# A change to a kernel

A Trainium2 kernel in raw Bass for eight cores. Each change is traced through the code before it is run; then its result is given, and at the end why.

## The inputs

From the reference program:

~~~python
kernel_name = 'mk_prb_d1_jaxref_2048_498bf7'
def setup_inputs(seed: int = 0):
    np.random.seed(seed)
    _w = jnp.asarray
    def _L0_attn_setup():
        import jax, jax.numpy as jnp
        import numpy as np
        H = 16
        KVH = 4
        G = H // KVH
        HD = 128
        D = 2048
        BASE = 10000.0
        def _rope(x, cos, sin):
            half = HD // 2
            x1, x2 = (x[..., :half], x[..., half:])
            return jnp.concatenate([x1 * cos - x2 * sin, x1 * sin + x2 * cos], axis=-1)
        key = jax.random.key(seed)
        ks = jax.random.split(key, 5)
        B, S = (2, 2048)
        x = jax.random.normal(ks[0], (B, S, D), dtype=jnp.float32)
        Wq = jax.random.normal(ks[1], (D, H * HD), dtype=jnp.float32) * 0.02
        Wk = jax.random.normal(ks[2], (D, KVH * HD), dtype=jnp.float32) * 0.02
        Wv = jax.random.normal(ks[3], (D, KVH * HD), dtype=jnp.float32) * 0.02
        Wo = jax.random.normal(ks[4], (H * HD, D), dtype=jnp.float32) * 0.02
        return {'x': x, 'Wq': Wq, 'Wk': Wk, 'Wv': Wv, 'Wo': Wo}
    _L0_attn_in = _L0_attn_setup()
    def _L0_ffn_setup():
        import jax, jax.numpy as jnp
        import numpy as np
        HIDDEN = 2048
        INTER = 8192
        MOE_INTER = 1024
        N_ROUTED = 8
        NUM_LOCAL = 8
        TOP_K = 2
        B, S = (4, 2048)
        def _mlp(x, gw, uw, dw):
            g = x @ gw.T
            u = x @ uw.T
            return g * jax.nn.sigmoid(g) * u @ dw.T
        key = jax.random.key(seed)
        ks = jax.random.split(key, 8)
        std = 0.02
        return {'hidden_states': jax.random.normal(ks[0], (B, S, HIDDEN), jnp.float32), 'router_weight': jax.random.normal(ks[1], (N_ROUTED, HIDDEN), jnp.float32) * std, 'sh_gate': jax.random.normal(ks[2], (INTER, HIDDEN), jnp.float32) * std, 'sh_up': jax.random.normal(ks[3], (INTER, HIDDEN), jnp.float32) * std, 'sh_down': jax.random.normal(ks[4], (HIDDEN, INTER), jnp.float32) * std, 'r_gate': jax.random.normal(ks[5], (MOE_INTER, HIDDEN), jnp.float32) * std, 'r_up': jax.random.normal(ks[6], (MOE_INTER, HIDDEN), jnp.float32) * std, 'r_down': jax.random.normal(ks[7], (HIDDEN, MOE_INTER), jnp.float32) * std}
    _L0_ffn_in = _L0_ffn_setup()
    _d = {
        "L0_attn_x": _L0_attn_in["x"],
        "L0_attn_Wq": _L0_attn_in["Wq"],
        "L0_attn_Wk": _L0_attn_in["Wk"],
        "L0_attn_Wv": _L0_attn_in["Wv"],
        "L0_attn_Wo": _L0_attn_in["Wo"],
        "L0_ffn_router_weight": _L0_ffn_in["router_weight"],
        "L0_ffn_sh_gate": _L0_ffn_in["sh_gate"],
        "L0_ffn_sh_up": _L0_ffn_in["sh_up"],
        "L0_ffn_sh_down": _L0_ffn_in["sh_down"],
        "L0_ffn_r_gate": _L0_ffn_in["r_gate"],
        "L0_ffn_r_up": _L0_ffn_in["r_up"],
        "L0_ffn_r_down": _L0_ffn_in["r_down"],
    }
    _x0 = _d["L0_attn_x"]
    _d["L0_attn_x"] = jax.random.normal(jax.random.fold_in(jax.random.key(seed), 1), (2, 8192, 2048), dtype=_x0.dtype)
    del _x0
    return _d
~~~

## The kernel

This version passes the check below. Parts that the changes do not touch are left out, as marked.

~~~python
import math
import numpy as np
import ml_dtypes
import concourse.bass as bass
import concourse.mybir as mybir
from concourse.bass_utils import run_bass_kernel_spmd
from concourse.alu_op_type import AluOpType
from contextlib import ExitStack
F32 = mybir.dt.float32
BF16 = mybir.dt.bfloat16
AF = mybir.ActivationFunctionType
AX = mybir.AxisListType.X
MUL, ADD, SUB = AluOpType.mult, AluOpType.add, AluOpType.subtract
EQ = AluOpType.is_equal
S = 8192
D = 2048
NO = S // 4
NCH = D // 128
NG = S // 512
NB = NO // 512
NSH, NRT = 64, 8
NK = NSH + NRT
NDC = NK + 16
PIECES = ((0, 32), (32, 64), (64, NDC))
NP = NK * NB
GU = 32 * NP
DOWN = 16 * NDC
QUADS = NDC // 8
NSLOTS = 15
FREE = 7
SCALE = 1.0 / math.sqrt(128.0)
ESHIFT = -20.0
def view(ap, extra, dims):
    return bass.AP(ap.tensor, ap.offset + extra,
                   [list(ap.ap[0])] + [list(d) for d in dims])
def attention_steps():
    out = []
    for blk in range(NB):
        for h in range(16):
            for kg in range(4 * blk + 4):
                for half in range(2):
                    out.append((16 * blk + h, blk, h, kg, half, max(-1, kg - 4 * blk)))
    return out
def build():
    nc = bass.Bass("TRN2", target_bir_lowering=False)
    def dram(name, shape, dt, kind):
        return nc.dram_tensor(name, shape, dt, kind=kind).ap()
    xb = dram("xb", [S, D], F32, "ExternalInput")
# ... lines 49 to 51 left out
    wq = dram("wq", [16, 128, D], F32, "ExternalInput")
    wgu = dram("wgu", [NK, 128, 2 * D], F32, "ExternalInput")
    wdo = dram("wdo", [16, 128, NDC * 128], F32, "ExternalInput")
    rw = dram("rw", [128, NCH * 8], F32, "ExternalInput")
    tabk = dram("tabk", [NG, 128, 1024], F32, "ExternalInput")
    tabq = dram("tabq", [NB, 128, 1024], F32, "ExternalInput")
    maskt = dram("maskt", [128, 512], BF16, "ExternalInput")
    ident = dram("ident", [128, 128], BF16, "ExternalInput")
    yt = dram("yt", [D, NO], F32, "ExternalOutput")
    wdo_b = dram("wdo_b", [16, 128, NDC * 128], BF16, "Internal")
    kv_d = dram("kv_d", [4, 128, NG, 1024], BF16, "Internal")
    q_d = dram("q_d", [NB * 16, 128, 512], BF16, "Internal")
    xn_d = dram("xn_d", [NB, 128, NCH, 512], BF16, "Internal")
    act_d = dram("act_d", [NB, 128, NDC, 512], BF16, "Internal")
    steps = attention_steps()
    NS = len(steps)
    NU = 16 * NB
    first = [s == 0 or steps[s - 1][0] != steps[s][0] for s in range(NS)]
    last = [s == NS - 1 or steps[s + 1][0] != steps[s][0] for s in range(NS)]
    end_of = [s for s in range(NS) if last[s]]
    RATE = (GU + NB * DOWN) * 0.88 / NS
    NSLOT = NS + 2
    spos = [int((s + 1) * RATE) for s in range(NSLOT + 2)]
    masks_to = []
    for s in range(NS):
        masks_to.append((masks_to[-1] if s else 0) + (steps[s][5] >= 0))
    NRING, NKVR, NQR = 4, 6, 3
    def gate_end(n):
        return 32 * n + 16
    def up_end(n):
        return 32 * n + 32
    def down_end(j):
        return GU + NDC * (j + 1)
    def tile_end(w):
        if w < NK:
            return up_end(NB * w + NB - 1)
        j, p = divmod(w - NK, 3)
        return down_end(j) - NDC + PIECES[p][1]
    NTILES = NK + 48 * NB
    def products(j, i):
        blk, d = divmod(j, 16)
        if d < 15:
            return (45 + QUADS) * blk + 3 * d + 1 + [q for q in range(3) if PIECES[q][0] <= i][-1]
        return (45 + QUADS) * blk + 46 + i // 8
    def tile_used(e, w):
        if w < NK:
            e.wait_ge(s_u, NB * (w + 1))
        else:
            j, p = divmod(w - NK, 3)
            e.wait_ge(s_dn, products(j, PIECES[p][1] - 1))
    with ExitStack() as top:
        def sem(name):
            return top.enter_context(nc.semaphore(name))
        def sems(name, n):
            return [sem(f"{name}{i}") for i in range(n)]
        s_const, s_msk = sem("ident_in"), sem("mask_in")
        s_set = sem("const_set")
        s_wk, s_wv = sems("wk_in", 4), sems("wv_in", 4)
        s_prep = sems("prep", 4)
        s_x = sems("x_in", 5)
        s_st, s_ag, s_sq = sem("ln_stats"), sem("ln_aggr"), sem("ln_sqrt")
        s_rc, s_nb, s_norm = sem("ln_rcp"), sem("ln_bias"), sem("ln_norm")
        s_xt, s_xev = sem("xt_done"), sem("xt_evac")
        s_tab = sems("tab_in", 2)
        s_k, s_v = sem("k_mm"), sem("v_mm")
        s_r1, s_rope, s_vc = sem("rope_parts"), sem("rope_done"), sem("v_copy")
        s_kvst = sems("kv_store", 2)
        s_xnst = sems("xn_store", 2)
        s_xq = sems("xq_in", NB)
        s_wq = sems("wq_in", 2)
        s_tq = sems("tabq_in", NB)
        s_q, s_qr1, s_qrope = sem("q_mm"), sem("qrope_parts"), sem("qrope_done")
        s_qst = sems("q_store", 3)
        s_rwi, s_rwc = sem("rw_in"), sem("rw_cast")
        s_rt, s_rs, s_re = sem("router_mm"), sem("router_step"), sem("router_exp")
        s_cw, s_dg = sem("comb_weight"), sem("comb_diag")
        s_cbm, s_cb = sem("comb_mm"), sem("comb_done")
        s_wg, s_wd = sems("gate_up_in", NRING), sems("down_in", NRING)
        s_u, s_dn = sem("up_mm"), sem("products_mm")
        s_kv = sems("kvc_in", NKVR)
        s_qi = sems("q_in", NQR)
        s_s, s_exp, s_mk, s_sum = sem("score_mm"), sem("exp_done"), sem("masked"), sem("summed")
        s_pv, s_f, s_hi, s_hl = sem("pv_mm"), sem("folded"), sem("sum_hi"), sem("sum_hilo")
        s_l, s_ri, s_nm = sem("rowsum_mm"), sem("rowsum_rcp"), sem("attn_norm")
        s_ast = sems("attn_store", 2)
        s_aost = sems("act_store", NB)
        s_in = sems("chunks_in", NSLOTS)
# ... lines 139 to 143 left out
        two = top.enter_context(nc.psum_tensor("bank01", [128, 1024], F32)).ap()
        b32 = [two[:, 0:512], two[:, 512:1024]]
        b32 += [top.enter_context(nc.psum_tensor(f"bank{i}", [128, 512], F32)).ap()
# ... lines 147 to 154 left out
        def put(name, cols, dt, at=None):
            size = cols * (4 if dt is F32 else 2)
            where = cursor[0] if at is None else at[0]
            where = (where + 31) // 32 * 32
            assert where + size <= 229344, (name, where + size)
            if at is None:
                cursor[0] = where + size
            else:
                at[0] = where + size
            return nc.alloc_sbuf_tensor_at(name, [128, cols], dt, offset=where).ap()
        idb = put("idb", 128, BF16)
        ones_b = put("ones_b", 128, BF16)
        ones_f = put("ones_f", 128, F32)
        msk = put("msk", 512, BF16)
        c_shift = put("c_shift", 1, F32)
        c_eps = put("c_eps", 1, F32)
        comb = put("comb", 4 * NB, F32)
        combB = [put(f"combB{i}", 512, F32) for i in range(NB)]
        ring_at = [cursor[0]]
        ring = [put(f"ring{i}", 4096, BF16) for i in range(NRING)]
        tab_at = [cursor[0]]
        kvr = [put(f"kvr{i}", 1024, BF16) for i in range(NKVR)]
        qt = [put(f"qt{i}", 512, BF16) for i in range(NQR)]
        tokens = cursor[0]
        xn = [put(f"xn{i}", NCH * 512, BF16) for i in range(NB)]
        shared = cursor[0]
        wkb = put("wkb", NCH * 512, BF16, ring_at)
        wvb = put("wvb", NCH * 512, BF16, ring_at)
        at0 = [tokens]
        xbuf = [put(f"xbuf{i}", D, F32, at0) for i in range(5)]
        xnt = [put(f"xnt{i}", D, BF16, at0) for i in range(4)]
        assert at0[0] <= shared
        tab = [put(f"tab{i}", 1024, F32, tab_at) for i in range(2)]
        at1 = [shared]
        xnfm = [put(f"xnfm{i}", NCH * 512, BF16, at1) for i in range(2)]
        kvt = [put(f"kvt{i}", 4096, BF16, at1) for i in range(2)]
        t1 = put("t1", 512, F32, at1)
        t2 = put("t2", 512, F32, at1)
        stt = [put(f"stt{i}", 24, F32, at1) for i in range(4)]
        mvb = [put(f"mvb{i}", 2, F32, at1) for i in range(4)]
        rstd = [put(f"rstd{i}", 1, F32, at1) for i in range(4)]
        nbias = [put(f"nbias{i}", 1, F32, at1) for i in range(4)]
        wqt = [put(f"wqt{i}", D, BF16, at1) for i in range(2)]
        tq = [put(f"tq{i}", 1024, F32, at1) for i in range(NB)]
        qst = [put(f"qst{i}", 512, BF16, at1) for i in range(3)]
        rwf = put("rwf", NCH * 8, F32, at1)
        rwb = put("rwb", NCH * 8, BF16, at1)
        lgs = put("lgs", 32, F32, at1)
        eqv = put("eqv", 32, F32, at1)
# ... lines 204 to 227 left out
        def pair(ap, a):
            c0 = 128 * max(a, 0)
            return view(ap, c0, [(512, 2), (1, 512 - c0)])
        def stage2_done(e):
            e.wait_ge(s_qrope, 16 * NB)
            e.wait_ge(s_cb, NB)
            for i in range(3):
                e.wait_ge(s_qst[i], 16 * len(range(i, 16 * NB, 3)))
        block = top.enter_context(nc.Block())
        @block.gpsimd
        def _(e):
            for t in range(4):
                e.wait_ge(s_x[t], 16)
                e.dma_start(out=wkb[:, D * t:D * t + D], in_=wk[t]).then_inc(s_wk[t], 16)
            for t in range(4):
                e.dma_start(out=wvb[:, D * t:D * t + D],
                            in_=wv[:, D * t:D * t + D]).then_inc(s_wv[t], 16)
            def load_tile(w):
                if w >= NRING:
                    tile_used(e, w - NRING)
                e.dma_start(out=ring[w % NRING][:, :], in_=wgu[w]).then_inc(s_wg[w % NRING], 16)
            for h in range(16):
                if h >= 2:
                    e.wait_ge(s_q, NB * (h - 1))
                else:
                    e.wait_ge(s_norm, 4 * NG - 8)
                e.dma_start(out=wqt[h % 2][:, :], in_=wq[h]).then_inc(s_wq[h % 2], 16)
                if h in (3, 6, 9, 12):
                    load_tile(h // 3 - 1)
            for w in range(4, NK):
                load_tile(w)
                i = w - 4
                if i < 48:
                    d, (lo_c, hi_c) = i // 3, PIECES[i % 3]
                    if i >= 4:
                        e.wait_ge(s_prep[i % 4], 16 * (i // 4))
                    e.dma_start(out=wdo_b[d][:, lo_c * 128:hi_c * 128],
                                in_=wdo[d][:, lo_c * 128:hi_c * 128]
                                ).then_inc(s_prep[i % 4], 16)
        @block.sync
        def _(e):
            def load_x(n):
                if n < 4 * NG:
                    if n >= 5:
                        e.wait_ge(s_norm, n - 4)
                    e.dma_start(out=xbuf[n % 5][:, :],
                                in_=xb[n * 128:(n + 1) * 128, :]).then_inc(s_x[n % 5], 16)
            def load_tab(g):
                if g < NG:
                    if g >= 2:
                        e.wait_ge(s_rope, 4 * (g - 1))
                    e.dma_start(out=tab[g % 2][:, :], in_=tabk[g]).then_inc(s_tab[g % 2], 16)
            load_x(0)
            e.dma_start(out=idb[:, :], in_=ident).then_inc(s_const, 16)
            for n in range(1, 5):
                load_x(n)
            load_tab(0)
            for n in range(5, 12):
                load_x(n)
            def load_own_tokens():
                e.wait_ge(s_norm, 4 * NG)
                e.wait_ge(s_xnst[0], 16 * (NG // 2))
                e.wait_ge(s_xnst[1], 16 * (NG // 2))
                for blk in range(NB):
                    if blk == 2:
                        e.wait_ge(s_xt, 4 * NG)
                    e.dma_start(out=xn[blk][:, :],
                                in_=xn_d[blk].rearrange("p c t -> p (c t)")).then_inc(s_xq[blk], 16)
                for blk in range(NB):
                    e.dma_start(out=tq[blk][:, :], in_=tabq[blk]).then_inc(s_tq[blk], 16)
            for g in range(NG):
                load_tab(g + 1)
                e.wait_ge(s_xev, 4 * g + 1)
# ... lines 301 to 303 left out
                for n in range(4 * g + 12, 4 * g + 16):
                    load_x(n)
                if g == NG - 1:
                    load_own_tokens()
                e.wait_ge(s_rope, 4 * (g + 1))
# ... lines 309 to 312 left out
            def load_kv(c):
                _, _, h, kg, _, _ = steps[2 * c]
                if c >= NKVR:
                    e.wait_ge(s_pv, 2 * (c - NKVR) + 2)
                e.dma_start(out=kvr[c % NKVR][:, :],
                            in_=kv_d[h // 4][:, kg, :]).then_inc(s_kv[c % NKVR], 16)
            def load_q(u):
                if u >= NQR:
                    e.wait_ge(s_s, end_of[u - NQR] + 1)
                e.dma_start(out=qt[u % NQR][:, :], in_=q_d[u]).then_inc(s_qi[u % NQR], 16)
            e.dma_start(out=rwf[:, :], in_=rw).then_inc(s_rwi, 16)
            e.dma_start(out=msk[:, :], in_=maskt).then_inc(s_msk, 16)
            e.wait_ge(s_kvst[0], 16 * (NG // 2))
            e.wait_ge(s_kvst[1], 16 * (NG // 2))
            for c in range(NKVR):
                load_kv(c)
            for n in range(16 * NB):
                h, blk = n // NB, n % NB
                e.wait_ge(s_qrope, n + 1)
                e.dma_start(out=q_d[16 * blk + h], in_=qst[n % 3][:, :]).then_inc(s_qst[n % 3], 16)
                if n >= 20 and n % 4 == 0 and n // 4 - 5 < NQR:
                    u = n // 4 - 5
                    e.wait_ge(s_qst[NB * u % 3], 16 * (NB * u // 3 + 1))
                    load_q(u)
            todo = []
            for w in range(NK, NTILES):
                todo.append((tile_end(w - NRING), "w", w))
            chunk_steps = [s for s in range(NS) if steps[s][4] == 0]
            for c in range(NKVR, NS // 2):
                todo.append((spos[chunk_steps[c - NKVR] + 2] + 1, "kv", c))
            for u in range(NQR, NU):
                todo.append((spos[end_of[u - NQR]] + 1, "q", u))
            for u in range(NU):
                todo.append((spos[end_of[u] + 3] + 4, "ast", u))
            for n in range(NP):
                todo.append((up_end(n) + 8, "ao", n))
            for i in range(QUADS * NB):
                blk, q = i // QUADS, i % QUADS
                if 8 * q < NK:
                    ready = up_end(NB * (8 * q + 7) + blk) + 40
                else:
                    ready = spos[end_of[16 * blk + 8 * (q - NK // 8) + 7] + 3] + 30
                if i < FREE:
                    free = 0
                elif i < NSLOTS:
                    free = up_end(NP - NB + (i - FREE) // 2)
                else:
                    old = i - NSLOTS
                    free = down_end(16 * (old // QUADS) + 15) - NDC + 8 * (old % QUADS) + 8
                todo.append((max(ready, free), "chunks", i))
            for j in range(16 * NB):
                todo.append((down_end(j - 3) + 3 if j >= 3 else GU + 10, "xr", j))
                todo.append((down_end(j) + 4, "y", j))
            stage2_done(e)
            for _, kind, i in sorted(todo):
                if kind == "w":
                    j, p = divmod(i - NK, 3)
                    d, (lo_c, hi_c) = j % 16, PIECES[p]
                    tile_used(e, i - NRING)
                    if j < 16:
                        t = i - NK
                        e.wait_ge(s_prep[t % 4], 16 * (t // 4 + 1))
                    e.dma_start(out=ring[i % NRING][:, 0:(hi_c - lo_c) * 128],
                                in_=wdo_b[d][:, lo_c * 128:hi_c * 128]
                                ).then_inc(s_wd[i % NRING], 16)
                elif kind == "kv":
                    load_kv(i)
                elif kind == "q":
                    load_q(i)
                elif kind == "ast":
                    e.wait_ge(s_nm, i + 1)
                    e.dma_start(out=act_d[i // 16][:, NK + i % 16, :],
                                in_=ast[i % 2][:, :]).then_inc(s_ast[i % 2], 16)
                elif kind == "ao":
# ... lines 387 to 390 left out
                elif kind == "chunks":
                    blk, q = i // QUADS, i % QUADS
                    if 8 * q < NK:
                        e.wait_ge(s_aost[blk], 16 * (8 * q + 8))
                    else:
                        done = 16 * blk + 8 * (q - NK // 8) + 8
                        e.wait_ge(s_ast[0], 8 * done)
                        e.wait_ge(s_ast[1], 8 * done)
                    if FREE <= i < NSLOTS:
                        e.wait_ge(s_u, NP - NB + (i - FREE) // 2 + 1)
                    elif i >= NSLOTS:
                        old, q8 = divmod(i - NSLOTS, QUADS)
                        e.wait_ge(s_dn, products(16 * old + 15, 8 * q8 + 7))
                    e.dma_start(out=slots[i % NSLOTS][:, :],
                                in_=act_d[blk][:, 8 * q:8 * q + 8, :].rearrange("p c t -> p (c t)")
                                ).then_inc(s_in[i % NSLOTS], 16)
                elif kind == "xr":
                    blk, d = i // 16, i % 16
                    if i == 0:
                        for b in range(NB):
                            e.wait_ge(s_aost[b], 16 * NK)
                    if i >= 3:
                        e.wait_ge(s_ev, i - 2)
                    e.dma_start(out=xr[i % 3][:, :],
                                in_=xot[d * 128:(d + 1) * 128, blk * 512:(blk + 1) * 512]
                                ).then_inc(s_xr[i % 3], 16)
                else:
                    blk, d = i // 16, i % 16
                    e.wait_ge(s_ev, i + 1)
                    e.dma_start(out=yt[d * 128:(d + 1) * 128, blk * 512:(blk + 1) * 512],
                                in_=outb[i % 3][:, :]).then_inc(s_y[i % 3], 16)
            for i in range(3):
                e.wait_ge(s_y[i], 16 * len(range(i, 16 * NB, 3)))
        @block.tensor
        def _(e):
            def transposes(n):
                e.wait_ge(s_norm, n + 1)
                if n >= 2:
                    e.wait_ge(s_xev, n - 1)
                for c in range(NCH):
                    tr = e.transpose(ptx[n % 2][c // 8][:, 128 * (c % 8):128 * (c % 8) + 128],
                                     xnt[n % 4][:, 128 * c:128 * c + 128], idb[:, :])
                tr.then_inc(s_xt, 1)
            e.wait_ge(s_const, 16)
            for n in range(4):
                transposes(n)
            def keys(i):
                g, t = i // 4, i % 4
                if t == 0:
                    e.wait_ge(s_xev, 4 * (g + 1))
                if g == 0:
                    e.wait_ge(s_wk[t], 16)
                if i >= 2:
                    e.wait_ge(s_rope, i - 1)
                for c in range(NCH):
                    mm = e.matmul(pk[i % 2], wkb[:, D * t + 128 * c:D * t + 128 * c + 128],
                                  xnfm[g % 2][:, 512 * c:512 * c + 512],
                                  start=(c == 0), stop=(c == NCH - 1))
                mm.then_inc(s_k, 1)
            def vals(i):
                g, t = i // 4, i % 4
                if i >= 2:
                    e.wait_ge(s_vc, i - 1)
                for c in range(NCH):
                    if i == 0 and c % 4 == 0:
                        e.wait_ge(s_wv[c // 4], 16)
                    mm = e.matmul(pv[i % 2],
                                  xnfm[g % 2][:, 512 * c + 128 * t:512 * c + 128 * t + 128],
                                  wvb[:, 512 * c:512 * c + 512],
                                  start=(c == 0), stop=(c == NCH - 1))
                mm.then_inc(s_v, 1)
            for i in range(4):
                keys(i)
                transposes(i + 4)
            for i in range(4):
                vals(i)
            for i in range(4, 4 * NG):
                keys(i)
                if i + 4 < 4 * NG:
                    transposes(i + 4)
                vals(i)
            e.wait_ge(s_xev, 4 * NG)
            def router(blk):
                if blk:
                    e.wait_ge(s_rs, 8 * (blk - 1) + 1)
                else:
                    e.wait_ge(s_rwc, 1)
                for t in range(4):
                    for c in range(NCH):
                        mm = e.matmul(prt[:, 8 * t:8 * t + 8],
                                      xn[blk][:, c * 512 + t * 128:c * 512 + t * 128 + 128],
                                      rwb[:, c * 8:(c + 1) * 8],
                                      start=(c == 0), stop=(c == NCH - 1))
                mm.then_inc(s_rt, 1)
            def broadcast(blk):
                e.wait_ge(s_dg, blk + 1)
                e.wait_ge(s_set, 4)
                if blk:
                    e.wait_ge(s_cb, blk)
                e.matmul(pcb, ones_f[:, :], dg[:, :], start=True, stop=True).then_inc(s_cbm, 1)
            for n in range(16 * NB):
# ... lines 492 to 505 left out
                if n >= 16 and n % 8 == 0 and n < 48:
                    broadcast(n // 8 - 2)
            e.wait_ge(s_rope, 4 * NG)
            e.wait_ge(s_vc, 4 * NG)
            def scores(s):
                u, blk, h, kg, half, a = steps[s]
# ... lines 512 to 515 left out
                if first[s]:
                    e.wait_ge(s_qi[u % NQR], 16 * (u // NQR + 1))
                if half == 0:
                    c = s // 2
                    e.wait_ge(s_kv[c % NKVR], 16 * (c // NKVR + 1))
                if s:
                    e.wait_ge(s_exp, s)
# ... lines 523 to 544 left out
            def row_sums(u):
                e.wait_ge(s_hl, u + 1)
                e.wait_ge(s_set, 4)
                if u:
                    e.wait_ge(s_ri, u)
                e.matmul(psL, ones_b[:, :], hi[:, :], start=True, stop=False)
                e.matmul(psL, ones_b[:, :], lo[:, :], start=False, stop=True).then_inc(s_l, 1)
            done = 0
            slot = 0
            def attend():
                nonlocal slot
                while slot < NSLOT and spos[slot] <= done:
                    if slot < NS:
                        scores(slot)
                    if 1 <= slot <= NS:
                        values(slot - 1)
                    if slot >= 2 and last[slot - 2]:
                        row_sums(steps[slot - 2][0])
                    slot += 1
            for n in range(NP):
                w, blk = n // NB, n % NB
                if blk == 0:
                    e.wait_ge(s_wg[w % NRING], 16 * (w // NRING + 1))
                if n >= 2:
                    e.wait_ge(s_o1, n - 1)
                for c in range(NCH):
                    mm = e.matmul(psG[n % 2], ring[w % NRING][:, c * 128:(c + 1) * 128],
                                  xn[blk][:, c * 512:(c + 1) * 512],
                                  start=(c == 0), stop=(c == NCH - 1))
# ... lines 574 to 579 left out
                for c in range(NCH):
                    mm = e.matmul(psU, ring[w % NRING][:, D + c * 128:D + (c + 1) * 128],
                                  xn[blk][:, c * 512:(c + 1) * 512],
                                  start=(c == 0), stop=(c == NCH - 1))
# ... lines 584 to 586 left out
                    attend()
            e.wait_ge(s_o1, NP)
            for j in range(16 * NB):
                blk, d = j // 16, j % 16
                if j >= 2:
                    e.wait_ge(s_ev, j - 1)
                for i in range(NDC):
                    p = [q for q in range(3) if PIECES[q][0] <= i][-1]
                    lo_c, hi_c = PIECES[p]
                    w = NK + 3 * j + p
                    g = QUADS * blk + i // 8
                    if i == lo_c:
                        e.wait_ge(s_wd[w % NRING], 16 * ((w - NK) // NRING + 1))
                    if d == 0 and i % 8 == 0:
                        e.wait_ge(s_in[g % NSLOTS], 16 * (g // NSLOTS + 1))
                    mm = e.matmul(psG[j % 2],
                                  ring[w % NRING][:, (i - lo_c) * 128:(i - lo_c + 1) * 128],
                                  slots[g % NSLOTS][:, (i % 8) * 512:(i % 8) * 512 + 512],
                                  start=(i == 0), stop=(i == NDC - 1))
                    if i == hi_c - 1 or (d == 15 and i % 8 == 7):
                        mm.then_inc(s_dn, 1)
                    done += 1
                    attend()
        @block.vector
        def _(e):
            e.memset(c_shift[:, :], ESHIFT).then_inc(s_set, 1)
            e.memset(c_eps[:, :], 1e-5).then_inc(s_set, 1)
            e.memset(ones_b[:, :], 1.0).then_inc(s_set, 1)
            e.memset(ones_f[:, :], 1.0).then_inc(s_set, 1)
            def stats(n):
                if n >= 4 * NG:
                    return
                b = n % 4
                e.wait_ge(s_x[n % 5], 16 * (n // 5 + 1))
                if n >= 4:
                    e.wait_ge(s_ag, n - 3)
                for i in range(4):
                    op = e.bn_stats(stt[b][:, 6 * i:6 * i + 6],
                                    xbuf[n % 5][:, 512 * i:512 * i + 512])
                op.then_inc(s_st, 1)
                e.wait_ge(s_st, n + 1)
                if n >= 4:
                    e.wait_ge(s_nb, n - 3)
                e.bn_aggr(mvb[b][:, :], stt[b][:, :]).then_inc(s_ag, 1)
            def scales(n):
                if n >= 4 * NG:
                    return
                b = n % 4
                e.wait_ge(s_sq, n + 1)
                e.reciprocal(rstd[b][:, :], rstd[b][:, :]).then_inc(s_rc, 1)
                e.wait_ge(s_rc, n + 1)
                if n >= 4:
                    e.wait_ge(s_norm, n - 3)
                e.scalar_tensor_tensor(nbias[b][:, :], mvb[b][:, 0:1], -1.0, rstd[b][:, :],
                                       MUL, MUL).then_inc(s_nb, 1)
            def rotate(src, cs, dst, s_part, s_done, n):
                if n:
                    e.wait_ge(s_done, n)
                e.tensor_tensor(t1[:, :], src, cs[:, 0:512], MUL)
                e.tensor_tensor(t2[0:64, :], src[64:128, :], cs[64:128, 512:1024], MUL)
                e.tensor_tensor(t2[64:128, :], src[0:64, :], cs[0:64, 512:1024],
                                MUL).then_inc(s_part, 1)
                e.wait_ge(s_part, n + 1)
                e.tensor_tensor(dst, t1[:, :], t2[:, :], ADD).then_inc(s_done, 1)
            for n in range(8):
                stats(n)
                if n:
                    scales(n - 1)
            for i in range(4 * NG):
                g, t = i // 4, i % 4
                scales(i + 7)
                stats(i + 8)
                e.wait_ge(s_k, i + 1)
                if t == 0:
                    e.wait_ge(s_tab[g % 2], 16 * (g // 2 + 1))
                    if g >= 2:
                        e.wait_ge(s_kvst[g % 2], 16 * (g // 2))
                rotate(pk[i % 2], tab[g % 2], kvt[g % 2][:, 1024 * t:1024 * t + 512],
                       s_r1, s_rope, i)
            def router(blk):
                r0 = 8 * blk
                e.wait_ge(s_rt, blk + 1)
                if blk:
                    e.wait_ge(s_rs, r0)
                lg = view(lgs, 0, [(8, 4), (1, 8)])
                eq = view(eqv, 0, [(8, 4), (1, 8)])
                e.tensor_copy(lgs[:, :], prt[:, 0:32]).then_inc(s_rs, 1)
                e.wait_ge(s_rs, r0 + 1)
                e.reduce_max(m1[:, :], lg, axis=AX).then_inc(s_rs, 1)
                e.wait_ge(s_rs, r0 + 2)
                e.tensor_tensor(eq, lg, view(m1, 0, [(1, 4), (0, 8)]), EQ).then_inc(s_rs, 1)
                e.wait_ge(s_rs, r0 + 3)
                e.scalar_tensor_tensor(eqv[:, :], eqv[:, :], -1e30, lgs[:, :],
                                       MUL, ADD).then_inc(s_rs, 1)
                e.wait_ge(s_rs, r0 + 4)
                e.reduce_max(m2[:, :], eq, axis=AX).then_inc(s_rs, 1)
                e.wait_ge(s_rs, r0 + 5)
                e.tensor_tensor(m2[:, :], m2[:, :], m1[:, :], SUB).then_inc(s_rs, 1)
# ... lines 685 to 692 left out
                e.scalar_tensor_tensor(c, evv[:, :], 1.0, svv[:, :], ADD,
                                       MUL).then_inc(s_cw, 1)
                e.wait_ge(s_cw, blk + 1)
                if blk:
                    e.wait_ge(s_cbm, blk)
                for t in range(4):
                    op = e.tensor_scalar(dg[:, 128 * t:128 * t + 128], idb[:, :],
                                         comb[:, 4 * blk + t:4 * blk + t + 1], None, MUL)
                op.then_inc(s_dg, 1)
            e.wait_ge(s_rwi, 16)
            e.tensor_copy(rwb[:, :], rwf[:, :]).then_inc(s_rwc, 1)
            for n in range(16 * NB):
                h, blk = n // NB, n % NB
                e.wait_ge(s_q, n + 1)
                if h == 0:
                    e.wait_ge(s_tq[blk], 16)
                    if n == 0:
                        e.wait_ge(s_rope, 4 * NG)
                if n >= 3:
                    e.wait_ge(s_qst[n % 3], 16 * (n // 3))
                rotate(pq[n % 2], tq[blk], qst[n % 3][:, :], s_qr1, s_qrope, n)
                if n >= 8 and n % 8 == 1 and n < 40:
                    router(n // 8 - 1)
                if n >= 8 and n % 8 == 3 and n < 40:
                    weights(n // 8 - 1)
            stage2_done(e)
            e.wait_ge(s_msk, 16)
            def mask(s):
                u, blk, h, kg, half, a = steps[s]
                e.wait_ge(s_exp, s + 1)
                part = view(esb[s % 3], 128 * a, [(512, 2), (1, 128)])
                e.tensor_tensor(part, part, view(msk, 256 * half, [(128, 2), (1, 128)]),
                                MUL).then_inc(s_mk, 1)
            def add_up(s):
# ... lines 727 to 730 left out
                if first[s]:
                    if u:
                        e.wait_ge(s_f, u)
                    e.tensor_copy(acc[:, :], esb[s % 3][:, :]).then_inc(s_sum, 1)
                else:
                    e.wait_ge(s_sum, s)
                    e.tensor_tensor(pair(acc, a), pair(acc, a), pair(esb[s % 3], a),
                                    ADD).then_inc(s_sum, 1)
            def fold_sums(u):
                e.wait_ge(s_sum, end_of[u] + 1)
                if u:
                    e.wait_ge(s_hl, u)
                e.tensor_tensor(fold[:, :], acc[:, 0:512], acc[:, 512:1024], ADD).then_inc(s_f, 1)
                e.wait_ge(s_f, u + 1)
                if u:
                    e.wait_ge(s_l, u)
                e.tensor_copy(hi[:, :], fold[:, :]).then_inc(s_hi, 1)
                e.wait_ge(s_hi, u + 1)
                e.tensor_tensor(lo[:, :], fold[:, :], hi[:, :], SUB).then_inc(s_hl, 1)
            def normalise(u):
                e.wait_ge(s_l, u + 1)
                if u:
                    e.wait_ge(s_nm, u)
                e.reciprocal(rinv[:, :], psL).then_inc(s_ri, 1)
                e.wait_ge(s_ri, u + 1)
                if u >= 2:
                    e.wait_ge(s_ast[u % 2], 16 * (u // 2))
                e.tensor_tensor(ast[u % 2][:, :], psO[u % 2], rinv[:, :], MUL).then_inc(s_nm, 1)
            def gate(u):
                e.wait_ge(s_th, u + 1)
                if u:
                    e.wait_ge(s_act, u)
                e.scalar_tensor_tensor(gt[:, :], th[u % 2][:, :], 1.0, psG[u % 2],
                                       ADD, MUL).then_inc(s_o1, 1)
# ... lines 765 to 779 left out
            def result(j):
                e.wait_ge(s_dn, products(j, NDC - 1))
                e.wait_ge(s_xr[j % 3], 16 * (j // 3 + 1))
                if j >= 3:
                    e.wait_ge(s_y[j % 3], 16 * (j // 3))
                e.tensor_tensor(outb[j % 3][:, :], psG[j % 2], xr[j % 3][:, :],
                                ADD).then_inc(s_ev, 1)
            todo = []
            for s in range(NS):
# ... lines 789 to 791 left out
                if last[s]:
                    todo.append((spos[s + 1] + 0.2, "fold", steps[s][0]))
                    todo.append((spos[s + 3] + 0.1, "norm", steps[s][0]))
            for u in range(NP):
                todo.append((gate_end(u) + 6.3, "gate", u))
# ... lines 797 to 799 left out
            for _, kind, i in sorted(todo):
# ... lines 801 to 804 left out
                elif kind == "fold":
                    fold_sums(i)
                elif kind == "norm":
                    normalise(i)
                elif kind == "gate":
                    gate(i)
                elif kind == "up":
                    up(i)
                else:
                    result(i)
        @block.scalar
        def _(e):
            e.wait_ge(s_set, 2)
            def root(n):
                if n < 4 * NG:
                    b = n % 4
                    e.wait_ge(s_ag, n + 1)
                    if n >= 4:
                        e.wait_ge(s_norm, n - 3)
                    e.activation(rstd[b][:, :], mvb[b][:, 1:2], AF.Sqrt,
                                 bias=c_eps[:, :]).then_inc(s_sq, 1)
            def norm(n):
                if n < 4 * NG:
                    b = n % 4
                    e.wait_ge(s_nb, n + 1)
                    if n >= 4:
                        e.wait_ge(s_xt, n - 3)
                    e.activation(xnt[b][:, :], xbuf[n % 5][:, :], AF.Identity,
                                 bias=nbias[b][:, :], scale=rstd[b][:, :]).then_inc(s_norm, 1)
            def evacuate(n):
                if n < 4 * NG:
                    g, t = n // 4, n % 4
                    e.wait_ge(s_xt, n + 1)
                    if t == 0 and g >= 2:
                        e.wait_ge(s_v, 4 * (g - 1))
                        e.wait_ge(s_xnst[g % 2], 16 * (g // 2))
                    e.copy(view(xnfm[g % 2], 128 * t, [(512, 8), (1, 128)]),
                           view(ptx[n % 2][0], 0, [(128, 8), (1, 128)]))
                    e.copy(view(xnfm[g % 2], 4096 + 128 * t, [(512, 8), (1, 128)]),
                           view(ptx[n % 2][1], 0, [(128, 8), (1, 128)])).then_inc(s_xev, 1)
            def copy_v(i):
                g, t = i // 4, i % 4
                e.wait_ge(s_v, i + 1)
                if t == 0 and g >= 2:
                    e.wait_ge(s_kvst[g % 2], 16 * (g // 2))
                e.copy(view(kvt[g % 2], 512 + 128 * t, [(1024, 4), (1, 128)]),
                       view(pv[i % 2], 0, [(128, 4), (1, 128)])).then_inc(s_vc, 1)
            for n in range(3):
                root(n)
                norm(n)
            for n in range(4):
                evacuate(n)
                root(n + 3)
                norm(n + 3)
            root(7)
            for i in range(4):
                if i:
                    norm(i + 6)
                evacuate(i + 4)
                root(i + 8)
            for i in range(4):
                copy_v(i)
            for i in range(4, 4 * NG):
                norm(i + 6)
                evacuate(i + 4)
                copy_v(i)
                root(i + 8)
            for blk in range(NB):
                e.wait_ge(s_rs, 8 * blk + 6)
                if blk:
                    e.wait_ge(s_cw, blk)
                e.activation(evv[:, :], m2[:, :], AF.Exp).then_inc(s_re, 1)
                e.wait_ge(s_cbm, blk + 1)
                e.copy(combB[blk][:, :], pcb).then_inc(s_cb, 1)
            stage2_done(e)
            def exps(s):
                a = steps[s][5]
                e.wait_ge(s_s, s + 1)
                if s >= 3:
                    e.wait_ge(s_pv, s - 2)
                    e.wait_ge(s_sum, s - 2)
                c0 = 128 * max(a, 0)
                e.activation(pair(esb[s % 3], a), view(psS, c0, [(512, 2), (1, 512 - c0)]),
                             AF.Exp, bias=c_shift[:, :], scale=SCALE).then_inc(s_exp, 1)
            def tanh(u):
                e.wait_ge(s_g, u + 1)
                if u >= 2:
                    e.wait_ge(s_o1, u - 1)
                e.activation(th[u % 2][:, :], psG[u % 2], AF.Tanh, scale=0.5).then_inc(s_th, 1)
# ... lines 894 to 901 left out
def _group_order(r):
    j = 4 * np.arange(128)
    return np.concatenate([j + q for q in [r] + [q for q in range(4) if q != r]])
# ... lines 905 to 913 left out
    def rows(w, parts):
        return np.asarray(w, f).reshape(parts, 128, -1).transpose(1, 0, 2)
    def packed(w, n):
        return np.asarray(w, f).reshape(NCH, 128, n, 128).transpose(2, 1, 0, 3).reshape(n, 128, D)
# ... lines 918 to 964 left out
~~~

## The check

Each version is built for the chip and then run in the instruction-level simulator with its race detector on. The run must end, and the outputs must be finite and agree with the reference within bounds. A version can fail by a data race, a semaphore race, a deadlock, NaN or inf, wrong values, a read of memory that it has not written, or a refusal by the build. The simulator fills memory that was never written with NaN and refuses most reads of bytes that still belong to an earlier tile. The race detector takes semaphore waits and drains, with what follows from them, as order. Queue order serves between TensorE's matmuls and transposes, except in the row-tile case below; on another engine it does not order a compute instruction's write after an earlier compute instruction's read, whatever the distance. It also counts as data races, when nothing orders them, two engines on one PSUM bank and 32-partition quadrant, reads included; two matmuls from different row tiles of one tiling mode into one bank and quadrant; and two Pool instructions in which different Q7 cores both read or both write the same 16 partitions, the cores being counted from each operand's start partition. A wait on an engine's compute instruction covers its earlier compute instructions. Most reads of SBUF or PSUM bytes last written under another tensor's name are refused, padding included.

## Change 1, to the kernel above

~~~diff
--- before.py
+++ after.py
@@ -75,19 +75,26 @@
     masks_to = []
     for s in range(NS):
         masks_to.append((masks_to[-1] if s else 0) + (steps[s][5] >= 0))
-    NRING, NKVR, NQR = 4, 6, 3
+    NRING, NKVR, NQR, NX = 4, 6, 3, 6
     def gate_end(n):
         return 32 * n + 16
     def up_end(n):
         return 32 * n + 32
     def down_end(j):
         return GU + NDC * (j + 1)
+    def column(j):
+        blk, d = divmod(j, 16)
+        return 15 - d if blk % 2 else d
+    def tile_of(j, p):
+        return NK + 3 * (j - j // 16) + p
+    last_use = {tile_of(j, p): (j, p) for j in range(16 * NB) for p in range(3)}
+    column_of = {tile_of(j, 0): column(j) for j in range(16 * NB)}
     def tile_end(w):
         if w < NK:
             return up_end(NB * w + NB - 1)
-        j, p = divmod(w - NK, 3)
+        j, p = last_use[w]
         return down_end(j) - NDC + PIECES[p][1]
-    NTILES = NK + 48 * NB
+    NTILES = tile_of(16 * NB - 1, 2) + 1
     def products(j, i):
         blk, d = divmod(j, 16)
         if d < 15:
@@ -97,7 +104,7 @@
         if w < NK:
             e.wait_ge(s_u, NB * (w + 1))
         else:
-            j, p = divmod(w - NK, 3)
+            j, p = last_use[w]
             e.wait_ge(s_dn, products(j, PIECES[p][1] - 1))
     with ExitStack() as top:
         def sem(name):
@@ -108,7 +115,7 @@
         s_set = sem("const_set")
         s_wk, s_wv = sems("wk_in", 4), sems("wv_in", 4)
         s_prep = sems("prep", 4)
-        s_x = sems("x_in", 5)
+        s_x = sems("x_in", NX)
         s_st, s_ag, s_sq = sem("ln_stats"), sem("ln_aggr"), sem("ln_sqrt")
         s_rc, s_nb, s_norm = sem("ln_rcp"), sem("ln_bias"), sem("ln_norm")
         s_xt, s_xev = sem("xt_done"), sem("xt_evac")
@@ -181,7 +188,7 @@
         wkb = put("wkb", NCH * 512, BF16, ring_at)
         wvb = put("wvb", NCH * 512, BF16, ring_at)
         at0 = [tokens]
-        xbuf = [put(f"xbuf{i}", D, F32, at0) for i in range(5)]
+        xbuf = [put(f"xbuf{i}", D, F32, at0) for i in range(NX)]
         xnt = [put(f"xnt{i}", D, BF16, at0) for i in range(4)]
         assert at0[0] <= shared
         tab = [put(f"tab{i}", 1024, F32, tab_at) for i in range(2)]
@@ -268,10 +275,10 @@
         def _(e):
             def load_x(n):
                 if n < 4 * NG:
-                    if n >= 5:
-                        e.wait_ge(s_norm, n - 4)
-                    e.dma_start(out=xbuf[n % 5][:, :],
-                                in_=xb[n * 128:(n + 1) * 128, :]).then_inc(s_x[n % 5], 16)
+                    if n >= NX:
+                        e.wait_ge(s_norm, n - NX + 1)
+                    e.dma_start(out=xbuf[n % NX][:, :],
+                                in_=xb[n * 128:(n + 1) * 128, :]).then_inc(s_x[n % NX], 16)
             def load_tab(g):
                 if g < NG:
                     if g >= 2:
@@ -284,6 +291,7 @@
             load_tab(0)
             for n in range(5, 12):
                 load_x(n)
+            e.dma_start(out=rwf[:, :], in_=rw).then_inc(s_rwi, 16)
             def load_own_tokens():
                 e.wait_ge(s_norm, 4 * NG)
                 e.wait_ge(s_xnst[0], 16 * (NG // 2))
@@ -320,7 +328,6 @@
                 if u >= NQR:
                     e.wait_ge(s_s, end_of[u - NQR] + 1)
                 e.dma_start(out=qt[u % NQR][:, :], in_=q_d[u]).then_inc(s_qi[u % NQR], 16)
-            e.dma_start(out=rwf[:, :], in_=rw).then_inc(s_rwi, 16)
             e.dma_start(out=msk[:, :], in_=maskt).then_inc(s_msk, 16)
             e.wait_ge(s_kvst[0], 16 * (NG // 2))
             e.wait_ge(s_kvst[1], 16 * (NG // 2))
@@ -366,11 +373,10 @@
             stage2_done(e)
             for _, kind, i in sorted(todo):
                 if kind == "w":
-                    j, p = divmod(i - NK, 3)
-                    d, (lo_c, hi_c) = j % 16, PIECES[p]
+                    t = i - NK
+                    d, (lo_c, hi_c) = column_of[i - t % 3], PIECES[t % 3]
                     tile_used(e, i - NRING)
-                    if j < 16:
-                        t = i - NK
+                    if t < 48:
                         e.wait_ge(s_prep[t % 4], 16 * (t // 4 + 1))
                     e.dma_start(out=ring[i % NRING][:, 0:(hi_c - lo_c) * 128],
                                 in_=wdo_b[d][:, lo_c * 128:hi_c * 128]
@@ -405,7 +411,7 @@
                                 in_=act_d[blk][:, 8 * q:8 * q + 8, :].rearrange("p c t -> p (c t)")
                                 ).then_inc(s_in[i % NSLOTS], 16)
                 elif kind == "xr":
-                    blk, d = i // 16, i % 16
+                    blk, d = i // 16, column(i)
                     if i == 0:
                         for b in range(NB):
                             e.wait_ge(s_aost[b], 16 * NK)
@@ -415,7 +421,7 @@
                                 in_=xot[d * 128:(d + 1) * 128, blk * 512:(blk + 1) * 512]
                                 ).then_inc(s_xr[i % 3], 16)
                 else:
-                    blk, d = i // 16, i % 16
+                    blk, d = i // 16, column(i)
                     e.wait_ge(s_ev, i + 1)
                     e.dma_start(out=yt[d * 128:(d + 1) * 128, blk * 512:(blk + 1) * 512],
                                 in_=outb[i % 3][:, :]).then_inc(s_y[i % 3], 16)
@@ -461,8 +467,8 @@
                 mm.then_inc(s_v, 1)
             for i in range(4):
                 keys(i)
+            for i in range(4):
                 transposes(i + 4)
-            for i in range(4):
                 vals(i)
             for i in range(4, 4 * NG):
                 keys(i)
@@ -593,7 +599,7 @@
                 for i in range(NDC):
                     p = [q for q in range(3) if PIECES[q][0] <= i][-1]
                     lo_c, hi_c = PIECES[p]
-                    w = NK + 3 * j + p
+                    w = tile_of(j, p)
                     g = QUADS * blk + i // 8
                     if i == lo_c:
                         e.wait_ge(s_wd[w % NRING], 16 * ((w - NK) // NRING + 1))
@@ -617,12 +623,12 @@
                 if n >= 4 * NG:
                     return
                 b = n % 4
-                e.wait_ge(s_x[n % 5], 16 * (n // 5 + 1))
+                e.wait_ge(s_x[n % NX], 16 * (n // NX + 1))
                 if n >= 4:
                     e.wait_ge(s_ag, n - 3)
                 for i in range(4):
                     op = e.bn_stats(stt[b][:, 6 * i:6 * i + 6],
-                                    xbuf[n % 5][:, 512 * i:512 * i + 512])
+                                    xbuf[n % NX][:, 512 * i:512 * i + 512])
                 op.then_inc(s_st, 1)
                 e.wait_ge(s_st, n + 1)
                 if n >= 4:
@@ -648,14 +654,15 @@
                                 MUL).then_inc(s_part, 1)
                 e.wait_ge(s_part, n + 1)
                 e.tensor_tensor(dst, t1[:, :], t2[:, :], ADD).then_inc(s_done, 1)
-            for n in range(8):
+            for n in range(5):
                 stats(n)
-                if n:
-                    scales(n - 1)
+                scales(n)
+            seen = [5, 6, 7, 8, 10, 12, 14]
             for i in range(4 * NG):
                 g, t = i // 4, i % 4
-                scales(i + 7)
-                stats(i + 8)
+                if i >= 6:
+                    scales(i + 7)
+                    stats(i + 8)
                 e.wait_ge(s_k, i + 1)
                 if t == 0:
                     e.wait_ge(s_tab[g % 2], 16 * (g // 2 + 1))
@@ -663,6 +670,11 @@
                         e.wait_ge(s_kvst[g % 2], 16 * (g // 2))
                 rotate(pk[i % 2], tab[g % 2], kvt[g % 2][:, 1024 * t:1024 * t + 512],
                        s_r1, s_rope, i)
+                if i < 6:
+                    for n in range(seen[i], seen[i + 1]):
+                        stats(n)
+                        if n < 13:
+                            scales(n)
             def router(blk):
                 r0 = 8 * blk
                 e.wait_ge(s_rt, blk + 1)
@@ -699,8 +711,6 @@
                     op = e.tensor_scalar(dg[:, 128 * t:128 * t + 128], idb[:, :],
                                          comb[:, 4 * blk + t:4 * blk + t + 1], None, MUL)
                 op.then_inc(s_dg, 1)
-            e.wait_ge(s_rwi, 16)
-            e.tensor_copy(rwb[:, :], rwf[:, :]).then_inc(s_rwc, 1)
             for n in range(16 * NB):
                 h, blk = n // NB, n % NB
                 e.wait_ge(s_q, n + 1)
@@ -711,6 +721,9 @@
                 if n >= 3:
                     e.wait_ge(s_qst[n % 3], 16 * (n // 3))
                 rotate(pq[n % 2], tq[blk], qst[n % 3][:, :], s_qr1, s_qrope, n)
+                if n == 0:
+                    e.wait_ge(s_rwi, 16)
+                    e.tensor_copy(rwb[:, :], rwf[:, :]).then_inc(s_rwc, 1)
                 if n >= 8 and n % 8 == 1 and n < 40:
                     router(n // 8 - 1)
                 if n >= 8 and n % 8 == 3 and n < 40:
@@ -815,6 +828,7 @@
         @block.scalar
         def _(e):
             e.wait_ge(s_set, 2)
+            e.activation(nbias[3][:, :], c_eps[:, :], AF.Sqrt, bias=c_eps[:, :])
             def root(n):
                 if n < 4 * NG:
                     b = n % 4
@@ -829,7 +843,7 @@
                     e.wait_ge(s_nb, n + 1)
                     if n >= 4:
                         e.wait_ge(s_xt, n - 3)
-                    e.activation(xnt[b][:, :], xbuf[n % 5][:, :], AF.Identity,
+                    e.activation(xnt[b][:, :], xbuf[n % NX][:, :], AF.Identity,
                                  bias=nbias[b][:, :], scale=rstd[b][:, :]).then_inc(s_norm, 1)
             def evacuate(n):
                 if n < 4 * NG:
@@ -849,23 +863,19 @@
                     e.wait_ge(s_kvst[g % 2], 16 * (g // 2))
                 e.copy(view(kvt[g % 2], 512 + 128 * t, [(1024, 4), (1, 128)]),
                        view(pv[i % 2], 0, [(128, 4), (1, 128)])).then_inc(s_vc, 1)
-            for n in range(3):
+            for n in range(4):
                 root(n)
                 norm(n)
-            for n in range(4):
-                evacuate(n)
-                root(n + 3)
-                norm(n + 3)
+                if n:
+                    evacuate(n - 1)
+            evacuate(3)
+            for n in range(4, 7):
+                root(n)
+                norm(n)
             root(7)
-            for i in range(4):
+            for i in range(4 * NG):
                 if i:
                     norm(i + 6)
-                evacuate(i + 4)
-                root(i + 8)
-            for i in range(4):
-                copy_v(i)
-            for i in range(4, 4 * NG):
-                norm(i + 6)
                 evacuate(i + 4)
                 copy_v(i)
                 root(i + 8)
~~~

### Trace

1. Hunks in order.
   - `NX = 6` joins the constants. `column`, `tile_of`, `last_use` and `column_of` are new; `tile_end`, `tile_used` and `NTILES` use them (ring slots, `s_wd`, `s_dn`).
   - `s_x` and `xbuf` grow from 5 to 6. `load_x`, `stats` and `norm` index with `NX`.
   - The `rwf` DMA moves to just after the first loads. The `rwb` cast moves behind the first query rotation.
   - Down tile loads, `xr` and `y` use the column helpers, and the products loop uses `tile_of`.
   - TensorE: `transposes(4..7)` move from between `keys(0..3)` to between `vals(0..3)`.
   - VectorE: the prologue runs n = 0..4; a list `seen` places `stats`/`scales` 5..13 after rotations 0..5.
   - ScalarE: a dummy Sqrt into `nbias[3]`; the prologue and first four trips are reordered, with `copy_v(i)` now inside the main loop.

2. Space for `xbuf`. Per partition, 6 × 8192 + 4 × 4096 = 65536 bytes; `xn` takes 4 × 16384 = 65536. `assert at0[0] <= shared` holds with equality. `xn[0..2]` now lie exactly over `xbuf`, and `xn[3]` over `xnt`. `load_own_tokens` waits `s_norm` 64 before any of them, and `s_xt` 64 at blk 2, so the last readers are covered.

3. `load_x` reuse: load n waits `s_norm, n - NX + 1`, that is norm(n−6) finished, and norm(n−6) is the last reader of that slot (its `stats` precedes it through `s_nb`). n = 6 waits for 1 and n = 11 for 6. `s_x[n % 6]` counts 16·(n//6+1); n = 11 gives 32. Consistent.

4. Does the dummy Sqrt race on `nbias[3]`? It reads `c_eps` after `s_set` 2, which is the second memset. The next writer is `scales(3)`, after `s_sq` 4, an increment of the later ScalarE instruction `root(3)`. A wait on an engine's compute instruction covers its earlier compute instructions, so the write is ordered.

5. `rwf`/`rwb`: `rwf` is in the `at1` sequence, separate from the other stage-1 buffers printed there. The cast waits `s_rwi` 16 and TensorE `router(0)` waits `s_rwc` 1. The cast now needs `s_q` 1 first. The place where TensorE calls `router` is in the left-out lines 492 to 505, so whether it follows the first query product cannot be read.

6. Snake tiles. j = 15 gives 72 + 45 and column 15; j = 16 gives 72 + 3·15 = 72 + 45 and column 15. j = 31 and j = 32 both give 72 + 90, column 0. `last_use` keeps the later j, so a slot is freed after the second use. Tile 72 + 48 (j = 17) waits on 72 + 44, j = 14, p = 2. `t < 48` covers the first sixteen columns, matching the `s_prep` counts. `NTILES` = 72 + 180 + 2 + 1 = 255. The arithmetic agrees.

7. Stage 1 start-up is now run by hand across three in-order instruction streams, since much was permuted.
   - TensorE: transposes 0..3; keys 0..3; then transposes(4), vals(0), transposes(5), vals(1), transposes(6), vals(2), transposes(7), vals(3); then keys(4).
   - VectorE: stats/scales 0..4; rotate(0), 5; rotate(1), 6; rotate(2), 7; rotate(3), 8 and 9; rotate(4), 10 and 11; rotate(5), 12, 13.
   - ScalarE: root/norm 0..3 with evacuate 0..3; root/norm 4..6; root(7); then per i: norm(i+6) if i, evacuate(i+4), copy_v(i), root(i+8).

8. First trips. `keys(0)` needs `s_xev` 4, and evacuate(3) comes before root(4): met. `scales(4)` needs `s_sq` 5 from root(4), which needs `s_ag` 5 from stats(4): met. rotate(0) gets `s_k` 1. stats(5) lets root(5) go, and scales(5) lets norm(5) go. keys(2) and keys(3) get `s_rope` 1 and 2 from rotations 0 and 1. After rotate(2), stats(7) gives root(7) its `s_ag` 8. No block so far.

9. After rotate(3), stats(8) raises `s_ag` to 9. ScalarE i = 0: evacuate(4) gets `s_xt` 5, copy_v(0) gets `s_v` 1, root(8) gets `s_ag` 9. scales(8) then passes. stats(9) raises `s_ag` to 10. ScalarE i = 1: norm(7), evacuate(5), copy_v(1), root(9) with `s_ag` 10. scales(9) passes on `s_sq` 10. VectorE has now finished trip i = 3, because `range(seen[3], seen[4])` is 8, 9.

10. Question: can ScalarE finish trip i = 2? norm(8) has `s_nb` 9 and `s_xt` 5. evacuate(6) gets `s_xt` 7, since transposes(6) needs `s_norm` 7. copy_v(2) gets `s_v` 3. Next is root(10), whose line is `e.wait_ge(s_ag, n + 1)`, that is `s_ag >= 11`. Only stats(10) makes the eleventh increment.

11. VectorE stands at trip i = 4, where `if i >= 6:` skips the early stats. It issues `e.wait_ge(s_k, i + 1)`, `s_k >= 5`, before rotate(4); stats(10) lies after that rotation, as `seen[4]` is 10. The fifth increment of `s_k` is keys(4).

12. TensorE reaches keys(4) with g = 1, t = 0: `e.wait_ge(s_xev, 4 * (g + 1))`, `s_xev >= 8`. The eighth increment is evacuate(7), in ScalarE trip i = 3, behind root(10) in the same stream. `s_xev` stays at 7.

13. The cycle closes: root(10) waits stats(10); stats(10) sits behind rotate(4); rotate(4) waits keys(4); keys(4) waits evacuate(7); evacuate(7) sits behind root(10). Could another stream break it? `s_ag`, `s_k` and `s_xev` each have a single producer, and none is on SyncE or GpSimd. In the earlier order stats(i+8) stood before the `s_k` wait, so stats(10) ran in trip 2; the new list places it two rotations later. The Trainium skill's overview says that each engine has its own instruction stream and that engines synchronise only through semaphores, so no later instruction on these three streams can release it.

14. Weighing: the snake tiles, the sixth buffer and the dummy activation trace cleanly, and the unseen router place comes later. The cycle is independent of timing and met in the second token group, before any output is stored. The forecast is a hang, with `s_ag` at 10, `s_k` at 4 and `s_xev` at 7.

Verdict before the run: it deadlocks (chance of passing: 3 in 100).

### Result

The version deadlocked.

~~~text
DeadlockException: Deadlock detected!
simulate(): machine quiescent with 5 timeline(s) still parked — deadlock:
  Core 0: ACT waits for DVE, DVE waits for PE, PE waits for ACT.
  Core 0: ACT is stuck at I-44203 (EventSemaphore, just before kernel.py:838): ln_aggr (Sem122) is 10 and must be >= 11. DVE I-33721 (BNStatsAggregate, kernel.py:636) would add 1, but comes 16 instructions after I-33705, where DVE is stuck; 53 more instructions would add to it.
  Core 0: DVE is stuck at I-33705 (EventSemaphore, just before kernel.py:651): k_mm (Sem131) is 4 and must be >= 5. PE I-4043 (Matmult, kernel.py:452) would add 1, but comes 17 instructions after I-4026, where PE is stuck; 59 more instructions would add to it.
  Core 0: PE is stuck at I-4026 (EventSemaphore, just before kernel.py:452): xt_evac (Sem128) is 7 and must be >= 8. ACT I-44211 (TensorCopy, kernel.py:857) would add 1, but comes 8 instructions after I-44203, where ACT is stuck; 56 more instructions would add to it.
  Core 0: PL is stuck at I-179 (EventSemaphore, just before kernel.py:261): ln_norm (Sem126) is 9 and must be >= 56. ACT I-44208 (Activation, kernel.py:846) would add 1, but comes 5 instructions after I-44203, where ACT is stuck; 54 more instructions would add to it.
  Core 0: SP is stuck at I-475 (EventSemaphore, just before kernel.py:280): ln_norm (Sem126) is 9 and must be >= 10. ACT I-44208 (Activation, kernel.py:846) would add 1, but comes 5 instructions after I-44203, where ACT is stuck; 54 more instructions would add to it.
~~~

## Trying a fix

Steps 10 to 13 found this cycle: `ln_aggr` 10 of 11 is root(10), `k_mm` 4 of 5 is rotate(4), `xt_evac` 7 of 8 is keys(4). `ln_norm` 9 holds only bystanders. A repair must place stats(10) before rotate(4); `seen[4]` is the faulty entry.

~~~diff
--- before.py
+++ after.py
@@ -658,5 +658,5 @@
                 stats(n)
                 scales(n)
-            seen = [5, 6, 7, 8, 10, 12, 14]
+            seen = [5, 6, 7, 8, 11, 12, 14]
             for i in range(4 * NG):
                 g, t = i // 4, i % 4
~~~

After rotate(3), stats(10) now releases root(10), so ScalarE reaches evacuate(7) and keys(4) can run. scales(10) needs only root(10), whose copy_v(2) depends on vals(2), ahead of keys(4). rotate(5) needs `s_vc` 3 through vals(4), so stats(11) may follow rotate(4). Counts, buffers and the hand-over at i = 6 stay the same. The remaining risk is a later fault that the hang hid, such as the router's place in the left-out lines; it weighs little. Chance of passing: 88 in 100.

The patched version passed the check.

The pass confirms that `stats(10)` before `rotate(4)` removes the cycle and that no hidden fault shows in the check; the patched version was not run on a chip. The patch cures the fault. It gives up only the deferral of one `stats`/`scales` pair past `rotate(4)`. The forecast's "`scales(10)` needs only root(10)" is too narrow: `e.wait_ge(s_norm, n - 3)` also asks for `norm(6)`, which comes earlier in ScalarE's stream. Its reason for `stats(11)` does not carry the conclusion: `stats(11)` may follow `rotate(4)` because `keys(4)` needs `evacuate(7)`, which stands ahead of `root(11)`, the first consumer of that count. "A repair must place stats(10) before rotate(4)" is too strict: by the printed code, moving `root(10)` behind `evacuate(7)` on ScalarE would also break the cycle (not run).

## Why change 1 failed

The rule: a call may stand behind a wait only if that wait does not depend on the call's own count. It comes from the printed code and the Trainium skill's overview: engines have their own instruction streams and meet only through semaphores. Before the change, `stats(i + 8)` stood ahead of the `s_k` wait of every trip, which kept these lines safe. A chip would hang too (not run), since the skill's page on hangs names unsatisfiable semaphore waits as a cause.

The trace in hindsight. Steps 10 to 13 reached the real cause; step 12 closed the link from `keys(4)` to `evacuate(7)`.

Step 1 is false in "`stats`/`scales` 5..13": `if n < 13:` stops `scales` at 12, and `scales(13)` runs in trip 6 through `scales(i + 7)`. Step 7 repeats this where its list of `stats`/`scales` pairs ends in "12, 13".

Step 13 is false in "two rotations later". `stats(10)` formerly stood before `rotate(2)` and now follows `rotate(4)`, so three more rotations precede it: 2, 3 and 4.

Neither error touches the cycle. Step 5 left the `router` call open, because its place is in left-out lines. The patched version's pass settles that doubt for the simulator. The snake tiles, the sixth buffer and the dummy Sqrt passed along with it, though no run tested any of them alone.

To carry over. When statistics calls are moved behind waits on another engine, as with `seen`, list for each moved call the first consumer of its count and check that the wait now before it does not depend on that consumer's own engine getting past that consumer. Do this at group boundaries such as `keys(4)`, where one wait covers four evacuations.
